# A change to a kernel

A Trainium2 kernel in Tile for eight cores. Each change is traced through the code before it is run; then its result is given, and at the end why.

## The inputs

From the reference program:

~~~python
kernel_name = 'mk_early_fusion_d1_tok_img1024_r4_447c3b'
~~~

The reference program's inputs, by name, type and shape, before any split over the cores:

~~~text
x: bfloat16 [16, 512, 256, 4]
txt: bfloat16 [16, 128, 256]
L0_tok_weight: bfloat16 [256, 4]
L0_tok_weighted_sum: bfloat16 [256, 256]
L0_attn_ln_g: bfloat16 [256]
L0_attn_ln_b: bfloat16 [256]
L0_attn_Wq: bfloat16 [256, 256]
L0_attn_bq: bfloat16 [256]
L0_attn_Wk: bfloat16 [256, 256]
L0_attn_bk: bfloat16 [256]
L0_attn_Wv: bfloat16 [256, 256]
L0_attn_bv: bfloat16 [256]
L0_attn_Wo: bfloat16 [256, 256]
L0_attn_bo: bfloat16 [256]
L0_ffn_router_w: bfloat16 [8, 256]
L0_ffn_w1: bfloat16 [8, 256, 1024]
L0_ffn_b1: bfloat16 [8, 1024]
L0_ffn_w2: bfloat16 [8, 1024, 256]
L0_ffn_b2: bfloat16 [8, 256]
~~~

## The kernel

This version passes the check below.

~~~python
import numpy as np
import concourse.bass as bass
import concourse.tile as tile
from concourse import mybir
from concourse.replica_groups import get_dma_mask_from_physical, logical_to_physical_core_id
AF = mybir.ActivationFunctionType
ALU = mybir.AluOpType
AX = mybir.AxisListType
F32 = mybir.dt.float32
BF = mybir.dt.bfloat16
F16 = mybir.dt.float16
I32 = mybir.dt.int32
U32 = mybir.dt.uint32
PSUM = bass.MemoryType.PSUM
DRAM = bass.MemoryType.DRAM
ENG = mybir.EngineType
NC = 8
NG = 3
TILES = ((("t", 0), ("t", 1), ("x", 0), ("x", 1)), (("x", 2), ("x", 3), ("x", 4), ("x", 5)), (("x", 6), ("x", 7)))
TT = tuple(len(t) for t in TILES)
TM = max(TT)
NF = 2
FT = (((0, 0), (0, 1), (0, 2), (0, 3), (1, 0), (1, 1)), ((1, 2), (1, 3), (2, 0), (2, 1)))
FN = tuple(len(t) for t in FT)
R = 256
E = 8
EPS = 1e-5
CAP = 1920.0
MAGIC = float(0x5F3759DF)
def input_shard_spec():
    ax = ("core_a", "core_b", "hbm")
    return {"x": (None, ax, None, None), "txt": (None, ax, None)}
def _consts():
    p = np.arange(128)
    t, b = p // 16, p % 16
    cols = {}
    cols["negid"] = -np.eye(128)
    cols["lstr"] = p[:, None] < p[None, :]
    cols["ones"] = np.ones((128, 128))
    cols["sb"] = b[:, None] == b[None, :]
    cols["st"] = (b[:, None] == b[None, :]) & (t[:, None] < t[None, :])
    cols["ind"] = b[:, None] == np.arange(16)[None, :]
    lb = np.zeros((128, 128))
    lb[0:16] = np.arange(16)[:, None] < b[None, :]
    bt = np.zeros((128, 128))
    bt[0:16] = np.arange(16)[:, None] == b[None, :]
    cols["lb"] = lb
    cols["bt"] = bt
    cols["hm"] = p[:, None] // 16 == np.arange(8)[None, :]
    names, off, parts = {}, 0, []
    for k, v in cols.items():
        names[k] = (off, v.shape[1])
        off += v.shape[1]
        parts.append(v.astype(np.float32))
    packed = np.concatenate(parts, 1).astype(np.float32)
    cm = np.zeros((8, 16, 8), np.float32)
    for c in range(8):
        cm[c] = (np.arange(8) < c)[None, :]
    return names, packed, cm.reshape(8, 128)
def kernel(tc, ins, outs):
    nc = tc.nc
    out = outs[0]
    names, packed, cmt = _consts()
    d_packed = nc.inline_tensor(packed.astype(np.float16), name="c_packed")
    d_ident = nc.inline_tensor(np.eye(128, dtype=np.float16), name="c_ident")
    d_cm = nc.inline_tensor(cmt, name="c_cm")
    from contextlib import ExitStack
    with ExitStack() as st:
        W = st.enter_context(tc.tile_pool(name="w", bufs=1))
        WE = st.enter_context(tc.tile_pool(name="we", bufs=1))
        A = st.enter_context(tc.tile_pool(name="a", bufs=1))
        L = st.enter_context(tc.tile_pool(name="l", bufs=2))
        PT = st.enter_context(tc.tile_pool(name="pt", bufs=2, space=PSUM))
        PM = st.enter_context(tc.tile_pool(name="pm", bufs=3, space=PSUM))
        FM = st.enter_context(tc.tile_pool(name="fm", bufs=3, space=PSUM))
        DR = st.enter_context(tc.tile_pool(name="dr", bufs=1, space=DRAM))
        nc.scalar.preload_act_table_set("exp_and_others")
        ident = W.tile([128, 128], F16, name="ident")
        nc.scalar.dma_start(ident[:], d_ident[:, :])
        identb = W.tile([128, 128], BF, name="identb")
        nc.vector.tensor_copy(identb[:], ident[:])
        x = ins["x"]
        txt = ins["txt"]
        xt = {}
        def load_tile(g, j, eng):
            a = j % 2
            kind, n = TILES[g][j - a]
            t0 = 8 * n
            if kind == "x":
                t = L.tile([128, 1024], BF, name="xin", bufs=8)
                eng.dma_start(t[:], x[:, t0:t0 + 16, :, :].rearrange("b (t a) i d -> a t b (i d)", a=2)[a])
            else:
                t = L.tile([128, 256], BF, name="junk")
                eng.dma_start(t[:], txt[:, t0:t0 + 16, :].rearrange("b (t a) d -> a t b d", a=2)[a])
            xt[g, j] = t
        wsum = W.tile([128, 2, 256], BF, name="wsum")
        wtk = W.tile([128, 2, 4], BF, name="wtk")
        nc.sync.dma_start(wsum[:], ins["L0_tok_weighted_sum"][:, :].rearrange("(k p) i -> p k i", p=128))
        nc.scalar.dma_start(wtk[:], ins["L0_tok_weight"][:, :].rearrange("(k p) d -> p k d", p=128))
        for j in (2, 3, 0, 1):
            load_tile(0, j, nc.sync if j % 2 == 0 else nc.scalar)
        QBs = [[W.tile([128, 8, 128 * TM], F16, name=f"QB{i}{m}") for m in range(2)] for i in range(2)]
        def zero(eng, t, n):
            for f in range(0, n, 2 * 2304):
                eng.memset(t[:, f:min(n, f + 2 * 2304)].bitcast(F32), 0.0)
        zero(nc.gpsimd, QBs[0][1][:].rearrange("p a b -> p (a b)"), 4096)
        cst = W.tile([128, packed.shape[1]], F16, name="cst")
        nc.gpsimd.dma_start(cst[:], d_packed[:, :])
        cn = {k: cst[:, o:o + n] for k, (o, n) in names.items()}
        vec = W.tile([16, 128], BF, name="vec")
        for i, nm in enumerate(["ln_g", "ln_b", "bq", "bk", "bv"]):
            nc.gpsimd.dma_start(vec[2 * i:2 * i + 2, :], ins["L0_attn_" + nm][:].rearrange("(k f) -> k f", k=2))
        wqkvo = {}
        for i, nm in enumerate("qkvo"):
            t = L.tile([128, 2, 256], BF, name="ys", bufs=4)
            (nc.scalar if i % 2 == 0 else nc.sync).dma_start(t[:], ins["L0_attn_W" + nm][:, :].rearrange("(k p) e -> p k e", p=128))
            wqkvo[nm] = t
        for g in (1, 2):
            for j in range(TT[g]):
                load_tile(g, j, nc.sync)
        rw = W.tile([8, 256], BF, name="rw")
        nc.gpsimd.dma_start(rw[:], ins["L0_ffn_router_w"][:, :])
        bo = W.tile([1, 256], BF, name="bo")
        nc.gpsimd.dma_start(bo[:], ins["L0_attn_bo"][:].rearrange("(a f) -> a f", a=1))
        KMs = [W.tile([128, 2, 2, 1152], F16, name=f"KM{i}") for i in range(2)]
        V1 = [W.tile([128, TT[g], 16, 17], F16, name=f"V1{g}") for g in range(NG)]
        zero(nc.vector, KMs[0][:].rearrange("p a b c -> p (a b c)"), 4608)
        for g in range(NG):
            nc.gpsimd.memset(V1[g][:, :, :, 16:17], 1.0)
        zero(nc.gpsimd, KMs[1][:].rearrange("p a b c -> p (a b c)"), 4608)
        zero(nc.gpsimd, QBs[1][1][:].rearrange("p a b -> p (a b)"), 4096)
        sel = W.tile([128, TM, 256], F16, name="sel")
        nc.gpsimd.tensor_copy(sel[:], ident[:, 1:1 + TM].unsqueeze(2).to_broadcast([128, TM, 256]))
        cTs = [W.tile([128, 128], F16, name=f"cT{g}") for g in range(NG)]
        for t in cTs:
            nc.gpsimd.memset(t[:], 0.0)
        b12 = W.tile([128, 1280], BF, name="b12")
        nc.gpsimd.memset(b12[:].bitcast(F32), 0.0)
        nc.gpsimd.dma_start(b12[0:8, 0:1024], ins["L0_ffn_b1"][:, :])
        nc.gpsimd.dma_start(b12[0:8, 1024:1280], ins["L0_ffn_b2"][:, :])
        pid = nc.sync.partition_id()
        cmask = W.tile([16, 8], F32, name="cmask")
        nc.sync.dma_start(cmask[:], d_cm[bass.ds(pid, 1), :].rearrange("a (p f) -> (a p) f", p=16))
        wex = {}
        def load_w(e, w, gate=None):
            w1v = w[:, 0:2048].rearrange("p (k f) -> p k f", k=2)
            w2v = w[:, 2048:4096].rearrange("p (c d) -> p c d", c=8)
            if gate is not None:
                nc.vector.tensor_copy(w[:, 2047:2049], gate)
            nc.sync.dma_start(w1v, ins["L0_ffn_w1"][e, :, :].rearrange("(k p) f -> p k f", p=128))
            nc.sync.dma_start(w2v, ins["L0_ffn_w2"][e, :, :].rearrange("(c p) d -> p c d", p=128))
            wex[e] = (w1v, w2v)
        for e in range(2):
            load_w(e, WE.tile([128, 4096], BF, name=f"wx{e}"))
        islot = W.tile([128, E * R // 2], F16, name="islot")
        nc.gpsimd.iota(islot[:], pattern=[[1, E * R // 2]], base=0, channel_multiplier=0, allow_small_or_imprecise_dtypes=True)
        rev = W.tile([128, 8], F32, name="rev")
        nc.gpsimd.iota(rev[:], pattern=[[-1, 8]], base=8, channel_multiplier=0, allow_small_or_imprecise_dtypes=True)
        yTs = [W.tile([128, 2, R], BF, name=f"yT{i}") for i in range(2)]
        for t in yTs:
            nc.gpsimd.memset(t[:], 0.0)
        hm = W.tile([128, 8], F32, name="hm")
        w2a = L.tile([128, 2, 256, 4], F16, name="hT")
        for k in range(2):
            nc.vector.tensor_tensor(
                w2a[:, k, :, :], wsum[:, k, :].unsqueeze(2).to_broadcast([128, 256, 4]),
                wtk[:, k, :].unsqueeze(1).to_broadcast([128, 256, 4]), ALU.mult)
        w2t = L.tile([128, 8, 256], F16, name="hT")
        for k in range(2):
            pt = FM.tile([128, 8, 128], F16, name="fm")
            for c in range(8):
                nc.tensor.transpose(pt[:, c, :], w2a[:, k, :, :].rearrange("p i d -> p (i d)")[:, 128 * c:128 * c + 128], ident[:])
            nc.scalar.copy(w2t[:, :, 128 * k:128 * k + 128], pt[:])
        bias = W.tile([128, 3, 2], F32, name="bias")
        bq4 = W.tile([128, 2], F32, name="bq4")
        woh = W.tile([128, 2, 256], F16, name="woh")
        rwT = W.tile([128, 2, 8], F16, name="rwT")
        wf = {}
        def prep():
            nc.vector.tensor_copy(hm[:], cn["hm"])
            pt = FM.tile([128, 16], BF, name="fm")
            nc.tensor.transpose(pt[:, 0:10], vec[0:10, :], identb[0:10, 0:10])
            vT = W.tile([128, 16], F32, name="vT")
            nc.vector.tensor_copy(vT[:, 0:10], pt[:, 0:10])
            vTb = W.tile([128, 16], BF, name="vTb")
            nc.vector.tensor_copy(vTb[:, 0:10], pt[:, 0:10])
            for nm in "qkv":
                t = W.tile([128, 2, 256], F16, name="wf" + nm)
                for k in range(2):
                    nc.vector.tensor_scalar(out=t[:, k, :], in0=wqkvo[nm][:, k, :], scalar1=vT[:, k:k + 1], scalar2=None, op0=ALU.mult)
                wf[nm] = t
            pb = FM.tile([128, 8], F32, name="fm")
            for ni, nm in enumerate("qkv"):
                for m in range(2):
                    for k in range(2):
                        nc.tensor.matmul(pb[:, 2 * ni + m:2 * ni + m + 1], lhsT=wqkvo[nm][:, k, 128 * m:128 * m + 128],
                                         rhs=vTb[:, 2 + k:3 + k], start=(k == 0), stop=(k == 1))
            nc.vector.tensor_tensor(bias[:].rearrange("p a b -> p (a b)"), pb[:, 0:6], vT[:, 4:10], ALU.add)
            nc.vector.tensor_scalar(out=bq4[:], in0=bias[:, 0, :], scalar1=0.25, scalar2=None, op0=ALU.mult)
            bvh = W.tile([128, 2], F16, name="bvh")
            nc.vector.tensor_copy(bvh[:], bias[:, 2, :])
            nc.vector.tensor_copy(woh[:], wqkvo["o"][:])
            yield
            pbo = FM.tile([1, 256], F32, name="fm")
            for m in range(2):
                nc.tensor.matmul(pbo[:], lhsT=bvh[:, m:m + 1], rhs=woh[:, m, :], start=(m == 0), stop=(m == 1))
            bof = W.tile([1, 256], F16, name="bof")
            nc.vector.tensor_tensor(bof[:], pbo[:], bo[:], ALU.add)
            nc.gpsimd.tensor_copy(sel[0:1, :, :], bof[:].unsqueeze(1).to_broadcast([1, TM, 256]))
            pt = FM.tile([128, 2, 8], BF, name="fm")
            for k in range(2):
                nc.tensor.transpose(pt[:, k, :], rw[:, 128 * k:128 * k + 128], identb[0:8, 0:8])
            nc.vector.tensor_copy(rwT[:], pt[:])
            yield
        lgj = W.tile([128, sum(FN), 8], F32, name="lgj")
        cpj = W.tile([128, sum(FN)], F32, name="cpj")
        cntl = W.tile([16, NF, 2, 8], F32, name="cntl")
        nc.gpsimd.memset(cntl[:], 0.0)
        yd = [DR.tile([E * R, 256], BF, name=f"yd{g}") for g in range(NF)]
        rb2 = W.tile([128, 4096], BF, name="rb2")
        rbuf = {}
        st_g = [dict() for _ in range(NG)]
        st_f = [dict() for _ in range(NF)]
        X3 = [A.tile([128, FN[f], 256], BF, name=f"x3b{f}") for f in range(NF)]
        PLG = [A.tile([128, FN[f], 8], F32, name=f"plg{f}") for f in range(NF)]
        def fkind(f, i):
            c, j = FT[f][i]
            return TILES[c][j]
        def rsqrt(eng, y, v, n):
            t = L.tile([128, n], F32, name=f"nt{n}")
            eng.tensor_scalar(out=y.bitcast(I32), in0=v.bitcast(I32), scalar1=-0.5, scalar2=MAGIC, op0=ALU.mult, op1=ALU.add)
            for _ in range(2):
                if eng is nc.vector:
                    eng.scalar_tensor_tensor(out=t[:], in0=y, scalar=-0.5, in1=y, op0=ALU.mult, op1=ALU.mult)
                    eng.tensor_tensor(t[:], t[:], v, ALU.mult)
                    eng.scalar_tensor_tensor(out=y, in0=t[:], scalar=1.5, in1=y, op0=ALU.add, op1=ALU.mult)
                else:
                    eng.tensor_tensor(t[:], y, y, ALU.mult)
                    eng.tensor_tensor(t[:], t[:], v, ALU.mult)
                    eng.tensor_scalar(out=t[:], in0=t[:], scalar1=-0.5, scalar2=1.5, op0=ALU.mult, op1=ALU.add)
                    eng.tensor_tensor(y, y, t[:], ALU.mult)
        def chain(g):
            S = st_g[g]
            T = TT[g]
            NP = T // 2
            N = 128 * T
            def mmt(shape, dt):
                return FM.tile(shape, dt, name="fm") if S.get("alt") else PM.tile(shape, dt, name="mm")
            def trt(shape, dt):
                return FM.tile(shape, dt, name="fm") if S.get("alt") else PT.tile(shape, dt, name="tr")
            h = A.tile([128, T, 256], F16, name=f"h{g}")
            stt = A.tile([128, T, 6], F32, name=f"st{g}")
            mv = A.tile([128, T, 2], F32, name=f"mv{g}")
            for j in range(T):
                if TILES[g][j][0] == "t":
                    nc.vector.tensor_copy(h[:, j, :], xt[g, j][:])
                    nc.vector.bn_stats(stt[:, j, :], xt[g, j][:])
                else:
                    pt = trt([128, 8, 128], BF)
                    for c in range(8):
                        nc.tensor.transpose(pt[:, c, :], xt[g, j][:, 128 * c:128 * c + 128], identb[:])
                    xT = L.tile([128, 8, 128], BF, name="xT")
                    if j % 2 == 0 and g == 0:
                        nc.vector.tensor_copy(xT[:], pt[:])
                    else:
                        nc.scalar.copy(xT[:], pt[:])
                    ph = mmt([128, 256], F32)
                    for c in range(8):
                        nc.tensor.matmul(ph[:], lhsT=xT[:, c, :], rhs=w2t[:, c, :], start=(c == 0), stop=(c == 7))
                    nc.vector.bn_stats(stt[:, j, :], ph[:])
                    nc.scalar.copy(h[:, j, :], ph[:])
                nc.vector.bn_aggr(mv[:, j, :], stt[:, j, :])
                yield "tok"
            ve = A.tile([128, 2, T], F32, name=f"ve{g}")
            eng = nc.vector if g == 0 else nc.gpsimd
            eng.tensor_scalar(out=ve[:, 1, :], in0=mv[:, :, 1], scalar1=1.0 + EPS, scalar2=EPS * EPS, op0=ALU.mult, op1=ALU.add)
            eng.tensor_scalar(out=ve[:, 0, :], in0=mv[:, :, 1], scalar1=EPS, scalar2=None, op0=ALU.add)
            rr = A.tile([128, 2, T], F32, name=f"rr{g}")
            rsqrt(eng, rr[:].rearrange("p a b -> p (a b)"), ve[:].rearrange("p a b -> p (a b)"), 2 * T)
            yield "ln1"
            zT = A.tile([128, 2, N], F16, name=f"zT{g % 2}")
            for pr_ in range(NP):
                z = L.tile([128, 2, 256], F16, name="z")
                for u in range(2):
                    i = 2 * pr_ + u
                    nc.vector.tensor_scalar(out=z[:, u, :], in0=h[:, i, :], scalar1=mv[:, i, 0:1], scalar2=rr[:, 1, i:i + 1], op0=ALU.subtract, op1=ALU.mult)
                pt = trt([128, 2, 256], F16)
                for u in range(2):
                    for k in range(2):
                        nc.tensor.transpose(pt[:, k, 128 * u:128 * u + 128], z[:, u, 128 * k:128 * k + 128], ident[:])
                if pr_ == 0:
                    nc.vector.tensor_copy(zT[:, :, 256 * pr_:256 * pr_ + 256], pt[:])
                else:
                    nc.scalar.copy(zT[:, :, 256 * pr_:256 * pr_ + 256], pt[:])
                yield "z"
            qT = A.tile([128, 2, N], F16, name=f"qT{g % 2}")
            QB = [QBs[g % 2][m][:, :, 0:N] for m in range(2)]
            S["QB"] = QB
            for m in (1, 0):
                for c0 in range(0, N, 512):
                    cw = min(512, N - c0)
                    pi = mmt([128, cw], F32)
                    for k in range(2):
                        nc.tensor.matmul(pi[:], lhsT=wf["q"][:, k, 128 * m:128 * m + 128], rhs=zT[:, k, c0:c0 + cw], start=(k == 0), stop=(k == 1))
                    nc.scalar.activation(qT[:, m, c0:c0 + cw], pi[:], AF.Identity, scale=0.25, bias=bq4[:, m:m + 1])
                for hh in range(8):
                    if m == 0 and g < 2:
                        nc.vector.tensor_scalar(out=QB[0][:, hh, :], in0=qT[:, m, :], scalar1=hm[:, hh:hh + 1], scalar2=None, op0=ALU.mult)
                    else:
                        nc.sync.dma_start(QB[m][16 * hh:16 * hh + 16, hh, :], qT[16 * hh:16 * hh + 16, m, :])
                yield "q"
            cc6 = L.tile([128, 8], F16, name="cc6")
            nc.gpsimd.memset(cc6[:], 1.0)
            nc.vector.scalar_tensor_tensor(out=cc6[:, 1:1 + T], in0=mv[:, :, 0], scalar=-1.0, in1=rr[:, 0, :], op0=ALU.mult, op1=ALU.mult)
            r1p = A.tile([128, T], F32, name=f"r1p{g}")
            nc.vector.tensor_scalar(out=r1p[:], in0=rr[:, 0, :], scalar1=1.0, scalar2=None, op0=ALU.add)
            sm2 = A.tile([128, 2, T], F32, name=f"sm2{g}")
            mn2 = A.tile([128, T], F32, name=f"mn2{g}")
            def keys(p_):
                KM = KMs[p_ % 2]
                for m in range(2):
                    pk = mmt([128, 256], F32)
                    for k in range(2):
                        nc.tensor.matmul(pk[:], lhsT=wf["k"][:, k, 128 * m:128 * m + 128], rhs=zT[:, k, 256 * p_:256 * p_ + 256], start=(k == 0), stop=(k == 1))
                    dg = KM[:, m, :, :].rearrange("p a (j c) -> p a j c", c=144)[:, :, :, 0:16]
                    src = pk[:].rearrange("p (a j b) -> p a j b", a=2, j=8)
                    nc.scalar.activation(dg, src, AF.Identity, bias=bias[:, 1, m:m + 1])
            def vals(p_):
                pv = mmt([128, 2, 256], F32)
                for u in range(2):
                    a = 2 * p_ + u
                    for k in range(2):
                        nc.tensor.matmul(pv[:, u, :], lhsT=zT[:, k, 128 * a:128 * a + 128], rhs=wf["v"][:, k, :], start=(k == 0), stop=(k == 1))
                nc.scalar.copy(V1[g][:, 2 * p_:2 * p_ + 2, :, 0:16], pv[:].rearrange("p u (h d) -> p u h d", h=16))
            keys(0)
            yield "k"
            r2 = A.tile([128, T], F32, name=f"r2{g}")
            def pair(p_):
                sl = slice(2 * p_, 2 * p_ + 2)
                KM = KMs[p_ % 2]
                ps = mmt([128, 2, 2, 128], F32)
                for u in range(2):
                    a = 2 * p_ + u
                    for m in range(2):
                        for j in range(8):
                            nc.tensor.matmul(ps[:, u, m, :].rearrange("p (h s) -> p h s", h=8), lhsT=KM[:, m, u, 128 * j:128 * j + 128],
                                             rhs=QB[m][:, :, 128 * a + 16 * j:128 * a + 16 * j + 16], start=(j == 0 and m == 0 and u == 0), stop=(j == 7), skip_group_check=True)
                sc = L.tile([128, 4, 128], F16, name="sc")
                nc.scalar.copy(sc[:], ps[:].rearrange("p u m c -> p (u m) c"))
                if p_ + 1 < NP:
                    keys(p_ + 1)
                yield "s1"
                pt = trt([128, 4, 128], F16)
                for um in range(4):
                    nc.tensor.transpose(pt[:, um, :], sc[:, um, :], ident[:])
                vals(p_)
                mx = L.tile([128, 4, 8], F16, name="mx")
                nc.vector.tensor_reduce(mx[:], pt[:].rearrange("p m (t q) -> p m t q", t=8), axis=AX.X, op=ALU.max)
                mxb = L.tile([128, 4, 8, 16], F16, name="mxb")
                nc.vector.tensor_copy(mxb[:], mx[:].unsqueeze(3).to_broadcast([128, 4, 8, 16]))
                yield "s2a"
                for um in range(4):
                    nc.tensor.matmul(ps[:, um // 2, um % 2, :], lhsT=mxb[:, um, :, :].rearrange("p t q -> p (t q)"), rhs=cn["negid"], start=False, stop=True, skip_group_check=True)
                Ex = L.tile([128, 2, 16, 16], F16, name="Ex")
                nc.scalar.activation(Ex[:], ps[:].rearrange("p u m (h s) -> p u (m h) s", h=8), AF.Exp)
                EB = L.tile([128, 2, 16, 128], F16, name="EB")
                for t in range(8):
                    if t < 6:
                        nc.vector.tensor_scalar(out=EB[:, :, :, 16 * t:16 * t + 16], in0=Ex[:], scalar1=hm[:, t:t + 1], scalar2=None, op0=ALU.mult)
                    else:
                        nc.scalar.activation(EB[:, :, :, 16 * t:16 * t + 16], Ex[:], AF.Copy, scale=hm[:, t:t + 1])
                if p_ == 0:
                    pt = trt([8, 128], F16)
                    nc.tensor.transpose(pt[:], cc6[:], ident[:])
                    nc.vector.tensor_copy(cTs[g][0:8, :], pt[:])
                yield "s2b"
                on = L.tile([128, 2, 16, 16], F16, name="on")
                for u in range(2):
                    a = 2 * p_ + u
                    po = mmt([128, 16, 17], F32)
                    for hh in range(16):
                        nc.tensor.matmul(po[:, hh, :], lhsT=EB[:, u, hh, :], rhs=V1[g][:, a, hh, :], start=True, stop=True)
                    rc = L.tile([128, 16], F32, name="rc")
                    nc.vector.reciprocal(rc[:], po[:, :, 16])
                    nc.vector.tensor_tensor(on[:, u], po[:, :, 0:16], rc[:].unsqueeze(2).to_broadcast([128, 16, 16]), ALU.mult)
                yield "o1"
                pt = trt([128, 2, 2, 128], F16)
                for u in range(2):
                    for m in range(2):
                        nc.tensor.transpose(pt[:, u, m, :], on[:, u].rearrange("p h d -> p (h d)")[:, 128 * m:128 * m + 128], ident[:])
                oT = L.tile([128, 2, 2, 128], F16, name="oT")
                nc.scalar.copy(oT[:], pt[:])
                yield "o2a"
                pw = mmt([128, 2, 256], F32)
                for u in range(2):
                    a = 2 * p_ + u
                    nc.tensor.matmul(pw[:, u, :], lhsT=cTs[g][:], rhs=sel[:, a, :], start=True, stop=False)
                    for m in range(2):
                        nc.tensor.matmul(pw[:, u, :], lhsT=oT[:, u, m, :], rhs=woh[:, m, :], start=False, stop=(m == 1))
                for u in range(2):
                    a = 2 * p_ + u
                    nc.vector.scalar_tensor_tensor(out=h[:, a, :], in0=h[:, a, :], scalar=r1p[:, a:a + 1], in1=pw[:, u, :], op0=ALU.mult, op1=ALU.add, accum_out=sm2[:, 0, a:a + 1])
                for u in range(2):
                    a = 2 * p_ + u
                    junk = L.tile([128, 256], BF, name="junk")
                    nc.scalar.activation(junk[:], h[:, a, :], AF.Square, accum_out=sm2[:, 1, a:a + 1])
                yield "o2b"
                ve2 = L.tile([128, 2], F32, name="ve2")
                eng = nc.gpsimd if g == 0 else nc.vector
                eng.tensor_scalar(out=mn2[:, sl], in0=sm2[:, 0, sl], scalar1=1.0 / 256, scalar2=None, op0=ALU.mult)
                eng.tensor_scalar(out=ve2[:], in0=sm2[:, 1, sl], scalar1=1.0 / 256, scalar2=EPS, op0=ALU.mult, op1=ALU.add)
                msq = L.tile([128, 2], F32, name="msq")
                eng.tensor_tensor(msq[:], mn2[:, sl], mn2[:, sl], ALU.mult)
                eng.tensor_tensor(ve2[:], ve2[:], msq[:], ALU.subtract)
                rsqrt(eng, r2[:, sl], ve2[:], 2)
                yield "x0"
                x3 = L.tile([128, 2, 256], F16, name="x3")
                for u in range(2):
                    i = 2 * p_ + u
                    nc.vector.tensor_scalar(out=x3[:, u, :], in0=h[:, i, :], scalar1=mn2[:, i:i + 1], scalar2=r2[:, i:i + 1], op0=ALU.subtract, op1=ALU.mult)
                f, i0 = next((f, FT[f].index((g, 2 * p_))) for f in range(NF) if (g, 2 * p_) in FT[f])
                nc.gpsimd.tensor_copy(X3[f][:, i0:i0 + 2, :], x3[:])
                yield "x1a"
                pt = trt([128, 2, 2, 128], F16)
                for u in range(2):
                    for k in range(2):
                        nc.tensor.transpose(pt[:, u, k, :], x3[:, u, 128 * k:128 * k + 128], ident[:])
                x3T = L.tile([128, 2, 2, 128], F16, name="x3T")
                nc.scalar.copy(x3T[:], pt[:])
                yield "x1b"
                pl = mmt([128, 2, 8], F32)
                for u in range(2):
                    for k in range(2):
                        nc.tensor.matmul(pl[:, u, :], lhsT=x3T[:, u, k, :], rhs=rwT[:, k, :], start=(k == 0), stop=(k == 1))
                nc.vector.tensor_copy(PLG[f][:, i0:i0 + 2, :], pl[:])
                yield "x1c"
            S["pair"] = pair
            S["h"] = h
            yield "ready"
        def route(g):
            S = st_f[g]
            T = FN[g]
            plg = PLG[g]
            def mmt(shape, dt):
                return PM.tile(shape, dt, name="mm")
            revb = rev[:].unsqueeze(1).to_broadcast([128, T, 8])
            mxl = L.tile([128, T], F32, name=f"mxl{g}")
            nc.vector.tensor_reduce(mxl[:], plg[:], axis=AX.X, op=ALU.max)
            mxlb = mxl[:].unsqueeze(2).to_broadcast([128, T, 8])
            oh = L.tile([128, T, 8], F32, name=f"oh0{g}")
            nc.vector.tensor_tensor(oh[:], plg[:], mxlb, ALU.is_equal)
            nc.vector.tensor_tensor(oh[:], oh[:], revb, ALU.mult)
            am = L.tile([128, T], F32, name=f"am{g}")
            nc.vector.tensor_reduce(am[:], oh[:], axis=AX.X, op=ALU.max)
            ohb = A.tile([128, T, 8], F16, name=f"ohb{g}")
            nc.vector.tensor_tensor(ohb[:], revb, am[:].unsqueeze(2).to_broadcast([128, T, 8]), ALU.is_equal)
            lg = lgj[:, sum(FN[:g]):sum(FN[:g + 1]), :]
            nc.vector.tensor_tensor(lg, plg[:], mxlb, ALU.subtract)
            pr = mmt([128, T + 1, 8], F32)
            nc.tensor.matmul(pr[:, 0:T, :], lhsT=cn["lstr"], rhs=ohb[:], start=True, stop=False, skip_group_check=True)
            for sh in range(1, T + 1):
                nc.tensor.matmul(pr[:, sh:T + 1, :], lhsT=cn["ones"], rhs=ohb[:, 0:T + 1 - sh, :], start=False, stop=(sh == T), skip_group_check=True)
            ne = A.tile([128, 8], I32, name=f"ne{g}")
            nc.vector.tensor_scalar(out=ne[:], in0=pr[:, T, :], scalar1=1.0, scalar2=float(R), op0=ALU.max, op1=ALU.min)
            es = L.tile([128, T], F32, name=f"es{g}")
            nc.vector.tensor_scalar(out=es[:], in0=am[:], scalar1=-float(R), scalar2=8.0 * R, op0=ALU.mult, op1=ALU.add)
            rk8 = L.tile([128, T, 8], F32, name=f"rk8{g}")
            rk = L.tile([128, T], F32, name=f"rk{g}")
            nc.vector.tensor_tensor(rk8[:], pr[:, 0:T, :], ohb[:], ALU.mult)
            nc.vector.tensor_reduce(rk[:], rk8[:], axis=AX.X, op=ALU.add)
            sid2 = A.tile([128, 2, T], F32, name=f"sid2{g}")
            nc.vector.tensor_scalar(out=sid2[:, 0, :], in0=rk[:], scalar1=float(R) - 0.5, scalar2=8192.0, op0=ALU.is_ge, op1=ALU.mult)
            nc.vector.tensor_tensor(rk[:], es[:], rk[:], ALU.add)
            nc.vector.tensor_tensor(sid2[:, 0, :], sid2[:, 0, :], rk[:], ALU.add)
            nc.vector.tensor_scalar(out=sid2[:, 1, :], in0=sid2[:, 0, :], scalar1=-4.0 * R, scalar2=None, op0=ALU.add)
            sidu = A.tile([128, T], U32, name=f"sidu{g}")
            nc.vector.tensor_copy(sidu[:], sid2[:, 0, :])
            S["ne"], S["sid2"], S["sidu"], S["ohb"], S["lg"] = ne, sid2, sidu, ohb, lg
            pc = mmt([16, 2, 8], F32)
            for sg, kind in enumerate("xt"):
                js = [j for j in range(T) if fkind(g, j)[0] == kind]
                for j in js:
                    nc.tensor.matmul(pc[:, sg, :], lhsT=cn["ind"], rhs=ohb[:, j, :], start=(j == js[0]), stop=(j == js[-1]))
                if js:
                    nc.vector.tensor_copy(cntl[:, g, sg, :], pc[:, sg, :])
        def chosen(g0, g1):
            t0, t1 = sum(FN[:g0]), sum(FN[:g1])
            lg = lgj[:, t0:t1, :]
            nc.scalar.activation(lg, lg, AF.Tanh, scale=0.5)
            dn = L.tile([128, t1 - t0, 8], F32, name=f"dn{t0}")
            nc.vector.tensor_scalar(out=dn[:], in0=lg, scalar1=-1.0, scalar2=1.0, op0=ALU.mult, op1=ALU.add)
            nc.vector.reciprocal(dn[:], dn[:])
            nc.vector.scalar_tensor_tensor(out=lg, in0=lg, scalar=1.0, in1=dn[:], op0=ALU.add, op1=ALU.mult)
            cp = cpj[:, t0:t1]
            nc.vector.tensor_reduce(cp, lg, axis=AX.X, op=ALU.add)
            nc.vector.reciprocal(cp, cp)
            for g in range(g0, g1):
                st_f[g]["cp"] = cpj[:, sum(FN[:g]):sum(FN[:g + 1])]
        wide = []
        def ffn(g, order):
            S = st_f[g]
            T = FN[g]
            ne = S["ne"]
            x3 = X3[g]
            Pc = {}
            def build_p(hf):
                for i in range(T):
                    P = L.tile([128, 4, R], BF, name="xin", bufs=8)
                    nc.vector.tensor_scalar(out=P[:].rearrange("p e r -> p (e r)"), in0=islot[:], scalar1=S["sid2"][:, hf, i:i + 1], scalar2=None, op0=ALU.is_equal)
                    Pc[hf, i] = P
            def dispatch(n):
                e = order[n]
                if n == 2:
                    build_p(1)
                rv = nc.tensor.value_load(ne[0:1, e:e + 1])
                sr = nc.tensor.shape_register(e)
                nc.tensor.move_shape([sr], [[(1, rv)]])
                ra = nc.scalar.value_load(ne[0:1, e:e + 1])
                sa = nc.scalar.shape_register(e)
                nc.scalar.move_shape([sa], [[(1, ra), (R, 2)]])
                sb = nc.tensor.shape_register(8 + e)
                nc.tensor.move_shape([sb], [[(0, rv)]])
                px = FM.tile([128, 2, R], F32, name="fm") if not wide else PM.tile([128, 2, R], F32, name="mm")
                for k in range(2):
                    for i in range(T):
                        nc.tensor.matmul(px[:, k, :].shape_from_register(sr), lhsT=x3[:, i, 128 * k:128 * k + 128],
                                         rhs=Pc[e // 4, i][:, e % 4, :].shape_from_register(sr), start=(i == 0), stop=(i == T - 1))
                xs = L.tile([128, 2, R], BF, name="xs")
                nc.scalar.activation(xs[:].shape_from_register(sa), px[:].shape_from_register(sa), AF.Copy)
                return e, xs, sr, sb, sa
            def flush(e, yT):
                pt = FM.tile([128, 2, 256], BF, name="fm") if not wide else PT.tile([128, 2, 256], BF, name="tr")
                for s in range(2):
                    for k in range(2):
                        nc.tensor.transpose(pt[:, s, 128 * k:128 * k + 128], yT[:, k, 128 * s:128 * s + 128], identb[:])
                ys = L.tile([128, 2, 256], BF, name="ys", bufs=4)
                nc.scalar.copy(ys[:], pt[:])
                nc.sync.dma_start(yd[g][R * e:R * e + R, :].rearrange("(s p) d -> p s d", p=128), ys[:])
            def mm1(e, xs, sr, sb, sa, hT, h4):
                w1t = wex[e][0]
                for q in (2 * h4, 2 * h4 + 1):
                    ph = FM.tile([128, 2, R], F32, name="fm")
                    for cc in range(2):
                        c = 2 * q + cc
                        o = ph[:, cc, :].shape_from_register(sr)
                        nc.tensor.matmul(o, lhsT=b12[:, 128 * c:128 * c + 128], rhs=identb[:, e:e + 1].to_broadcast([128, R]).shape_from_register(sb), start=True, stop=False)
                        for k in range(2):
                            nc.tensor.matmul(o, lhsT=w1t[:, k, 128 * c:128 * c + 128], rhs=xs[:, k, :].shape_from_register(sr), start=False, stop=(k == 1))
                    nc.scalar.activation(hT[:, 2 * q:2 * q + 2, :].shape_from_register(sa), ph[:].shape_from_register(sa), AF.Gelu)
            def mm2(n, e, sr, sb, sa, hT):
                w2e = wex[e][1]
                py = FM.tile([128, 2, R], F32, name="fm") if not wide else PM.tile([128, 2, R], F32, name="mm")
                for k in range(2):
                    o = py[:, k, :].shape_from_register(sr)
                    nc.tensor.matmul(o, lhsT=b12[:, 1024 + 128 * k:1152 + 128 * k], rhs=identb[:, e:e + 1].to_broadcast([128, R]).shape_from_register(sb), start=True, stop=False)
                    for c in range(8):
                        nc.tensor.matmul(o, lhsT=w2e[:, c, 128 * k:128 * k + 128], rhs=hT[:, c, :].shape_from_register(sr), start=False, stop=(c == 7))
                yT = yTs[n % 2]
                nc.scalar.activation(yT[:].shape_from_register(sa), py[:].shape_from_register(sa), AF.Copy)
                return (e, yT)
            build_p(0)
            yield
            cur = dispatch(0)
            yield
            prev = None
            for n in range(8):
                e, xs, sr, sb, sa = cur
                hT = L.tile([128, 8, R], BF, name="hT")
                mm1(e, xs, sr, sb, sa, hT, 0)
                if prev is not None:
                    pend = mm2(*prev)
                mm1(e, xs, sr, sb, sa, hT, 1)
                yield
                if n < 7:
                    cur = dispatch(n + 1)
                if prev is not None:
                    flush(*pend)
                prev = (n, e, sr, sb, sa, hT)
                yield
            flush(*mm2(*prev))
            yg = A.tile([128, T, 256], BF, name=f"x3b{g}")
            for i in range(T):
                nc.gpsimd.indirect_dma_start(out=yg[:, i, :], out_offset=None, in_=yd[g][:, :],
                                             in_offset=bass.IndirectOffsetOnAxis(ap=S["sidu"][:, i:i + 1], axis=0))
            S["yg"] = yg
        cnta = W.tile([16, NC, 16 * NF], F32, name="cnta")
        allb = W.tile([128, 8], F16, name="allb")
        nc.gpsimd.memset(allb[:], 0.0)
        base = W.tile([128, NF, 2, 8], F16, name="base")
        nc.gpsimd.memset(base[:], 0.0)
        def exchange():
            with tc.collective(replica_groups=[list(range(8))], shared_outs=[cnta[:]], sems=1) as cc:
                (rv,) = cc.sems
                inc = cc.remote_dma_broadcast_einops(cnta[:], cntl[:].rearrange("p a b e -> p (a b e)"), remote_sem=rv, repeat="R p f -> S p R f")
                cc.wait_inc(rv, inc, acquire=[cnta[:]])
            tot = W.tile([16, 2, 8, NC], F32, name="tot")
            v = cnta[:].rearrange("p c (g s e) -> p g s e c", g=NF, s=2)
            nc.vector.tensor_tensor(tot[:], v[:, 0], v[:, 1], ALU.add)
            for g in range(2, NF):
                nc.vector.tensor_tensor(tot[:], tot[:], v[:, g], ALU.add)
            sm = W.tile([16, 2, 8], F32, name="sm")
            nc.vector.tensor_reduce(sm[:], tot[:], axis=AX.X, op=ALU.add)
            nc.vector.tensor_tensor(allb[0:16, :], sm[:, 0, :], sm[:, 1, :], ALU.add)
            nc.vector.tensor_tensor(tot[:].rearrange("p s e c -> p (s e) c"), tot[:].rearrange("p s e c -> p (s e) c"),
                                    cmask[:].unsqueeze(1).to_broadcast([16, 16, 8]), ALU.mult)
            pre = W.tile([16, 2, 8], F32, name="pre")
            nc.vector.tensor_reduce(pre[:], tot[:], axis=AX.X, op=ALU.add)
            nc.vector.tensor_tensor(pre[:, 1, :], pre[:, 1, :], sm[:, 0, :], ALU.add)
            nc.vector.tensor_copy(base[0:16, 0, :, :], pre[:])
            for g in range(1, NF):
                nc.vector.tensor_tensor(base[0:16, g, :, :], base[0:16, g - 1, :, :], cntl[:, g - 1, :, :], ALU.add)
            for g in range(NF):
                S = st_f[g]
                T = FN[g]
                ohb = S["ohb"]
                pq = PM.tile([128, T, 8], F32, name="mm")
                nc.tensor.matmul(pq[:], lhsT=cn["st"], rhs=ohb[:], start=True, stop=False, skip_group_check=True)
                for kind in "xt":
                    js = [j for j in range(T) if fkind(g, j)[0] == kind]
                    if js:
                        for i0 in js[::2]:
                            nc.tensor.matmul(pq[:, i0, :], lhsT=cn["st"], rhs=ohb[:, i0 + 1, :], start=False, stop=False, skip_group_check=True)
                            nc.tensor.matmul(pq[:, i0 + 1, :], lhsT=cn["st"], rhs=ohb[:, i0, :], start=False, stop=False, skip_group_check=True)
                            nc.tensor.matmul(pq[:, i0 + 1, :], lhsT=ident[:], rhs=ohb[:, i0, :], start=False, stop=False, skip_group_check=True)
                            for i2 in range(js[0], i0):
                                for i in (i0, i0 + 1):
                                    nc.tensor.matmul(pq[:, i, :], lhsT=cn["sb"], rhs=ohb[:, i2, :], start=False, stop=False, skip_group_check=True)
                for i in range(T):
                    sg = 0 if fkind(g, i)[0] == "x" else 1
                    nc.tensor.matmul(pq[:, i, :], lhsT=cn["lb"], rhs=allb[:], start=False, stop=False, skip_group_check=True)
                    nc.tensor.matmul(pq[:, i, :], lhsT=cn["bt"], rhs=base[:, g, sg, :], start=False, stop=True, skip_group_check=True)
                q8 = L.tile([128, T, 8], F32, name=f"q8{g}")
                nc.vector.tensor_tensor(q8[:], pq[:], ohb[:], ALU.mult)
                gt = A.tile([128, T], F32, name=f"gt{g}")
                nc.vector.tensor_reduce(gt[:], q8[:], axis=AX.X, op=ALU.add)
                nc.vector.tensor_scalar(out=gt[:], in0=gt[:], scalar1=CAP - 0.5, scalar2=None, op0=ALU.is_lt)
                S["gt"] = gt
        def combine(g):
            S = st_f[g]
            nc.vector.tensor_tensor(S["gt"][:], S["gt"][:], S["cp"], ALU.mult)
            for i in range(FN[g]):
                nc.vector.scalar_tensor_tensor(out=S["yg"][:, i, :], in0=S["yg"][:, i, :], scalar=S["gt"][:, i:i + 1], in1=st_g[FT[g][i][0]]["h"][:, FT[g][i][1], :], op0=ALU.mult, op1=ALU.add)
        def send(cc, g):
            fin = st_f[g]["yg"]
            rv = cc.sems[sum(FN[:g]) // 2:sum(FN[:g + 1]) // 2]
            for arm in tc.SwitchCoreId([ENG.Pool], n=128):
                r = arm.logical % 8
                dst = logical_to_physical_core_id(arm.logical - r)
                mask = get_dma_mask_from_physical(arm.pa.phys, dst)
                pa = type(arm.pa).from_phys(dst, node_id=arm.node_id_4)
                for p_ in range(FN[g] // 2):
                    cc.remote_dma(rbuf[g][p_][:, r, :, :], fin[:, 2 * p_:2 * p_ + 2, :], remote_sem=rv[p_],
                                  pid=pa.pnc, routing_id=pa.rid, dma_engine_mask=mask)
                if r == 0:
                    n = 0
                    for q in range(8):
                        src = logical_to_physical_core_id(arm.logical + q)
                        n += bin(get_dma_mask_from_physical(src, arm.pa.phys)).count("1")
                    for p_ in range(FN[g] // 2):
                        cc.wait_inc(rv[p_], n, acquire=[rbuf[g][p_]])
        def store(g, engs, ps):
            qs = [{ENG.SP: nc.sync, ENG.Activation: nc.scalar, ENG.Pool: nc.gpsimd}[e] for e in engs]
            for arm in tc.SwitchCoreId(engs, n=128):
                if arm.logical % 8 == 0:
                    for p_ in ps:
                        kind, n0 = fkind(g, 2 * p_)
                        for r in range(8):
                            p0 = 64 * r + 8 * n0 if kind == "x" else 512 + 16 * r + 8 * n0
                            eng = qs[r % len(engs)]
                            eng.dma_start(out[:, p0:p0 + 16, :].rearrange("b (t a) d -> t b (a d)", a=2), rbuf[g][p_][:, r, :, :].rearrange("p a d -> p (a d)"))
        def go(it, n=99):
            for _ in range(n):
                if next(it, StopIteration) is StopIteration:
                    return
        def until(it, *tags):
            while True:
                t = next(it, None)
                if t is None or t in tags:
                    return
        ch = [chain(g) for g in range(NG)]
        pp_ = prep()
        for g in range(1, NG):
            st_g[g]["alt"] = True
        go(ch[0], 4)
        go(pp_, 1)
        go(ch[0], 1)
        go(ch[0], 2)
        go(ch[1], 1)
        go(ch[0], 2)
        go(pp_)
        go(ch[0], 2)
        go(ch[1], 3)
        hooks = {0: [(1, 3)], 1: [(1, 2), (2, 1)], 2: [(1, 2), (2, 2)], 3: [(2, 2)], 4: [(2, 1)], 5: [(2, 2)]}
        starts = [0, 1, 3, 4, 6]
        pairs = [(0, 0), (0, 1), (1, 0), (1, 1), (2, 0)]
        live = {}
        first = 13
        fr = None
        for rd in range(0, 16):
            if rd == 1:
                for e in range(2, 4):
                    load_w(e, WE.tile([128, 4096], BF, name=f"wx{e}"), st_g[0]["QB"][1][:, 0, 0:2])
            if rd == first:
                for g in range(1, NG):
                    st_g[g]["alt"] = False
                chosen(0, 1)
                fr = ffn(0, [0, 1, 2, 3, 4, 5, 6, 7])
                go(fr, 1)
            for i, (g, p) in enumerate(pairs):
                k = rd - starts[i]
                if k == 0:
                    live[i] = st_g[g]["pair"](p)
                if 0 <= k < 10:
                    go(live[i], 1)
                if k == 9 and i in (2, 4):
                    route(0 if i == 2 else 1)
            for (g, n) in hooks.get(rd, ()):
                go(ch[g], n)
            if fr is not None:
                go(fr, 2)
            if rd in (5, 7):
                for m in range(2):
                    load_w(4 + m + rd - 5, QBs[1 if rd == 5 else 0][m][:].rearrange("p a b -> p (a b)").bitcast(BF))
        wide.append(1)
        exchange()
        f1 = ffn(1, [0, 1, 2, 3, 4, 5, 6, 7])
        go(fr, 15)
        go(f1, 1)
        go(fr)
        v4 = lambda t: t.rearrange("p (r a d) -> p r a d", r=8, a=2)
        bufs = [v4(KMs[i][:].rearrange("p a b c -> p (a b c)")[:, 0:4096].bitcast(BF)) for i in range(2)]
        bufs += [v4(L.tile([128, 4096], BF, name="EB")[:]) for i in range(2)] + [v4(rb2[:])]
        rbuf[0], rbuf[1] = bufs[0:3], bufs[3:5]
        with tc.collective(replica_groups=[list(range(8))], shared_outs=bufs, sems=sum(FN) // 2) as cc:
            with tc.manual_schedule(engines={ENG.SP, ENG.DVE}):
                go(f1, 5)
                chosen(1, 2)
                go(f1, 2)
                combine(0)
                send(cc, 0)
                store(0, [ENG.Pool], [0])
                go(f1)
                store(0, [ENG.SP], [1, 2])
                combine(1)
                send(cc, 1)
                store(1, [ENG.SP, ENG.Activation, ENG.Pool], [0, 1])
~~~

## The check

Each version is built for the chip and then run in the instruction-level simulator with its race detector on. The run must end, and the outputs must be finite and agree with the reference within bounds. A version can fail by a data race, a semaphore race, a deadlock, NaN or inf, wrong values, a read of memory that it has not written, or a refusal by the build. The simulator fills memory that was never written with NaN and refuses most reads of bytes that still belong to an earlier tile. Tile gives a tile its slot at its first write; tiles of one tag take their slots in the order in which the code first writes them, while other ready work may be reordered; a deadlock over slots is found when the kernel is built.

## Change 1, to the kernel above

~~~diff
--- before.py
+++ after.py
@@ -23,6 +23,7 @@
 FT = (((0, 0), (0, 1), (0, 2), (0, 3), (1, 0), (1, 1)), ((1, 2), (1, 3), (2, 0), (2, 1)))
 FN = tuple(len(t) for t in FT)
 R = 256
+RC = R
 E = 8
 EPS = 1e-5
 CAP = 1920.0
@@ -156,6 +157,8 @@
         nc.gpsimd.iota(islot[:], pattern=[[1, E * R // 2]], base=0, channel_multiplier=0, allow_small_or_imprecise_dtypes=True)
         rev = W.tile([128, 8], F32, name="rev")
         nc.gpsimd.iota(rev[:], pattern=[[-1, 8]], base=8, channel_multiplier=0, allow_small_or_imprecise_dtypes=True)
+        spill = W.tile([128, max(FN)], F32, name="spill")
+        nc.gpsimd.iota(spill[:], pattern=[[128, max(FN)]], base=E * R, channel_multiplier=1, allow_small_or_imprecise_dtypes=True)
         yTs = [W.tile([128, 2, R], BF, name=f"yT{i}") for i in range(2)]
         for t in yTs:
             nc.gpsimd.memset(t[:], 0.0)
@@ -216,7 +219,7 @@
         cpj = W.tile([128, sum(FN)], F32, name="cpj")
         cntl = W.tile([16, NF, 2, 8], F32, name="cntl")
         nc.gpsimd.memset(cntl[:], 0.0)
-        yd = [DR.tile([E * R, 256], BF, name=f"yd{g}") for g in range(NF)]
+        yd = [DR.tile([E * R + 128 * FN[g], 256], BF, name=f"yd{g}") for g in range(NF)]
         rb2 = W.tile([128, 4096], BF, name="rb2")
         rbuf = {}
         st_g = [dict() for _ in range(NG)]
@@ -460,8 +463,11 @@
             nc.tensor.matmul(pr[:, 0:T, :], lhsT=cn["lstr"], rhs=ohb[:], start=True, stop=False, skip_group_check=True)
             for sh in range(1, T + 1):
                 nc.tensor.matmul(pr[:, sh:T + 1, :], lhsT=cn["ones"], rhs=ohb[:, 0:T + 1 - sh, :], start=False, stop=(sh == T), skip_group_check=True)
-            ne = A.tile([128, 8], I32, name=f"ne{g}")
-            nc.vector.tensor_scalar(out=ne[:], in0=pr[:, T, :], scalar1=1.0, scalar2=float(R), op0=ALU.max, op1=ALU.min)
+            ne = A.tile([128, 9], I32, name=f"ne{g}")
+            nc.vector.tensor_scalar(out=ne[:, 0:8], in0=pr[:, T, :], scalar1=1.0, scalar2=float(RC), op0=ALU.max, op1=ALU.min)
+            nm = L.tile([128, 1], F32, name=f"nm{g}")
+            nc.vector.tensor_reduce(nm[:], pr[:, T, :], axis=AX.X, op=ALU.max)
+            nc.vector.tensor_copy(ne[:, 8:9], nm[:])
             es = L.tile([128, T], F32, name=f"es{g}")
             nc.vector.tensor_scalar(out=es[:], in0=am[:], scalar1=-float(R), scalar2=8.0 * R, op0=ALU.mult, op1=ALU.add)
             rk8 = L.tile([128, T, 8], F32, name=f"rk8{g}")
@@ -469,9 +475,13 @@
             nc.vector.tensor_tensor(rk8[:], pr[:, 0:T, :], ohb[:], ALU.mult)
             nc.vector.tensor_reduce(rk[:], rk8[:], axis=AX.X, op=ALU.add)
             sid2 = A.tile([128, 2, T], F32, name=f"sid2{g}")
-            nc.vector.tensor_scalar(out=sid2[:, 0, :], in0=rk[:], scalar1=float(R) - 0.5, scalar2=8192.0, op0=ALU.is_ge, op1=ALU.mult)
+            ovf = L.tile([128, T], F32, name=f"ovf{g}")
+            spl = L.tile([128, T], F32, name=f"spl{g}")
+            nc.vector.tensor_scalar(out=ovf[:], in0=rk[:], scalar1=float(RC) - 0.5, scalar2=None, op0=ALU.is_ge)
             nc.vector.tensor_tensor(rk[:], es[:], rk[:], ALU.add)
-            nc.vector.tensor_tensor(sid2[:, 0, :], sid2[:, 0, :], rk[:], ALU.add)
+            nc.vector.tensor_tensor(spl[:], spill[:, 0:T], rk[:], ALU.subtract)
+            nc.vector.tensor_tensor(spl[:], spl[:], ovf[:], ALU.mult)
+            nc.vector.tensor_tensor(sid2[:, 0, :], rk[:], spl[:], ALU.add)
             nc.vector.tensor_scalar(out=sid2[:, 1, :], in0=sid2[:, 0, :], scalar1=-4.0 * R, scalar2=None, op0=ALU.add)
             sidu = A.tile([128, T], U32, name=f"sidu{g}")
             nc.vector.tensor_copy(sidu[:], sid2[:, 0, :])
@@ -578,11 +588,43 @@
                 prev = (n, e, sr, sb, sa, hT)
                 yield
             flush(*mm2(*prev))
+            yield
             yg = A.tile([128, T, 256], BF, name=f"x3b{g}")
             for i in range(T):
                 nc.gpsimd.indirect_dma_start(out=yg[:, i, :], out_offset=None, in_=yd[g][:, :],
                                              in_offset=bass.IndirectOffsetOnAxis(ap=S["sidu"][:, i:i + 1], axis=0))
             S["yg"] = yg
+        def dense(g):
+            S = st_f[g]
+            ne, x3 = S["ne"], X3[g]
+            rv = nc.values_load(ne[0:1, 8:9])
+            with tc.If(rv > RC):
+                for i in range(FN[g]):
+                    oh = L.tile([128, 8], F32, name="ohd")
+                    nc.vector.tensor_copy(oh[:], S["ohb"][:, i, :])
+                    pt = PM.tile([128, 2, 128], BF, name="mm")
+                    for k in range(2):
+                        nc.tensor.transpose(pt[:, k, :], x3[:, i, 128 * k:128 * k + 128], identb[:])
+                    xd = L.tile([128, 2, R], BF, name="xs")
+                    nc.scalar.copy(xd[:, :, 0:128], pt[:])
+                    acc = L.tile([128, 2, 256], BF, name="ys", bufs=4)
+                    nc.vector.memset(acc[:], 0.0)
+                    for e in range(8):
+                        w1t, w2e = wex[e]
+                        ob = identb[:, e:e + 1].to_broadcast([128, 128])
+                        hd = L.tile([128, 8, R], BF, name="hT")
+                        for c in range(8):
+                            ph = PM.tile([128, 128], F32, name="mm")
+                            nc.tensor.matmul(ph[:], lhsT=b12[:, 128 * c:128 * c + 128], rhs=ob, start=True, stop=False)
+                            for k in range(2):
+                                nc.tensor.matmul(ph[:], lhsT=w1t[:, k, 128 * c:128 * c + 128], rhs=xd[:, k, 0:128], start=False, stop=(k == 1))
+                            nc.scalar.activation(hd[:, c, 0:128], ph[:], AF.Gelu)
+                        py = PM.tile([128, 256], F32, name="mm")
+                        nc.tensor.matmul(py[:], lhsT=ob, rhs=b12[:, 1024:1280], start=True, stop=False)
+                        for c in range(8):
+                            nc.tensor.matmul(py[:], lhsT=hd[:, c, 0:128], rhs=w2e[:, c, :], start=False, stop=(c == 7))
+                        nc.vector.scalar_tensor_tensor(out=acc[:, 0, :], in0=py[:], scalar=oh[:, e:e + 1], in1=acc[:, 0, :], op0=ALU.mult, op1=ALU.add)
+                    nc.sync.dma_start(yd[g][E * R + 128 * i:E * R + 128 * i + 128, :], acc[:, 0, :])
         cnta = W.tile([16, NC, 16 * NF], F32, name="cnta")
         allb = W.tile([128, 8], F16, name="allb")
         nc.gpsimd.memset(allb[:], 0.0)
@@ -726,6 +768,8 @@
         f1 = ffn(1, [0, 1, 2, 3, 4, 5, 6, 7])
         go(fr, 15)
         go(f1, 1)
+        go(fr, 1)
+        dense(0)
         go(fr)
         v4 = lambda t: t.rearrange("p (r a d) -> p r a d", r=8, a=2)
         bufs = [v4(KMs[i][:].rearrange("p a b c -> p (a b c)")[:, 0:4096].bitcast(BF)) for i in range(2)]
@@ -739,6 +783,8 @@
                 combine(0)
                 send(cc, 0)
                 store(0, [ENG.Pool], [0])
+                go(f1, 9)
+                dense(1)
                 go(f1)
                 store(0, [ENG.SP], [1, 2])
                 combine(1)
~~~

### Trace

1. The diff, in order.
 - `RC = R` is a host constant, 256.
 - `spill` is a W tile [128, 6] F32 filled by a gpsimd iota.
 - `yd[g]` in DRAM grows from 2048 rows to 2048 + 128·FN[g], which is 2816 and 2560.
 - `ne` becomes [128, 9], column 8 holding the largest expert count through `nm` (tag nm{g}).
 - `ovf` and `spl` replace the 8192 offset in `sid2`.
 - `ffn` gains a `yield` between the last flush and the allocation of `yg`.
 - `dense(g)` is new: an all-engine register load, a `tc.If`, tags ohd, mm, xs, ys and hT, and a store into the spill rows.
 - The driver gains `go(fr, 1)` and `dense(0)` before `go(fr)`, and `go(f1, 9)` and `dense(1)` before `go(f1)`.

2. Spill index arithmetic. iota gives spill[p, i] = 2048 + 128·i + p. The last value is 2048 + 640 + 127 = 2815 for FN 6, inside 2816 rows; for FN 4 it is 2048 + 384 + 127 = 2559, inside 2560. All are exact in F32. With ovf 0, `spl` is 0 and sid2 equals es + rk as before. With ovf 1, sid2 = rk + (spill − rk) = spill. The half-1 index is spill − 1024 ≥ 1024, which matches nothing in `islot` (0 to 1023). For half 0 it is at least 2048, also no match. Closed.

3. The new route operands. `nm` reduces pr[:, T, :], a single PSUM input, into SBUF F32. `tensor_copy` casts it into ne column 8. Every partition of pr row T holds the full column sum from the `ones` matmuls, so partition 0 is right. Every `ne` column is written before a load. `pr` gains another DVE reader before the slot goes on, and the framework orders it. Closed.

4. Space. The additions are tens of bytes per slot: spill 24, ovf, spl, nm and ohd at most 32 each over two slots. The growth is small, so no sum is formed.

5. Generator position at `dense(0)`. Does the new `yield` really stop `fr` before `yg`? Yields in `ffn`: one after `build_p(0)`, one after `dispatch(0)`, two for each of n = 0 to 7, and the new one: 1 + 1 + 16 + 1 = 19. The twentieth `next` passes it, allocates `yg` and issues the gathers.
 Calls before the loop ends: at rd = 13 `go(fr, 1)` and `go(fr, 2)`, at rd = 14 `go(fr, 2)`, at rd = 15 `go(fr, 2)`, so 7. Then `go(fr, 15)` would bring the total to 22. Its twelfth call reaches yield 19 and its thirteenth runs to the end and raises StopIteration. So `fr` is exhausted before `go(f1, 1)`; the added `go(fr, 1)` and the later `go(fr)` do nothing. `dense(0)` is therefore traced after `yg`, not before.

6. What that does to slots. `X3[0]` is `A.tile(..., name="x3b0")` in pool A with bufs=1, and `yg` has the same tag `x3b0`. The order in the code is now: dispatch matmuls read X3[0]; `indirect_dma_start(out=yg[:, i, :] ...)` writes yg first; then `nc.tensor.transpose(pt[:, k, :], x3[:, i, ...])` in `dense(0)` reads X3[0] again. A release depends on all accessors, so yg's slot waits for those transposes.
 Could the scheduler place the If block before the gathers, since it needs nothing from yg? The block also holds `nc.sync.dma_start(yd[g][E * R + 128 * i: ...], acc[:, 0, :])`. The gathers read `yd[g][:, :]`, the whole tensor, earlier in the code, so this store has a write-after-read dependence on them. An If is scheduled as one unit with nothing from outside interleaved. The block waits for the gathers, the gathers wait for yg's slot, and the slot waits for the transposes inside the block. The cycle closes, whichever way the run-time condition would go.

7. Values, had it been built. For group 0 the 768 tokens over 8 experts average 96, so a count above 256 is not evident from the code. The branch may never be taken, but the slot cycle belongs to construction and does not depend on it.

8. Position at `dense(1)`. `f1` gets 1, 5, 2 and then 9 calls, 17 in all. Yields 1 and 2 come before the loop, and n = 7 gives yields 17 and 18. So `f1` stands just after mm1 of n = 7. The `hT` of n = 7 is written, and its reader `mm2(*prev)` comes only after `dense(1)`. X3[1] is still live and its yg is not yet made, so the fault of step 6 is absent here.

9. Tag hT at that point. The pool L gives this tag 2 slots. The tile of n = 6 is free after its mm2; the tile of n = 7 is live. `dense(1)` makes one `hd` of tag hT per (i, e), 4·8 = 32 tiles. The first takes the slot of n = 6; the block likely needs the slot of n = 7 as well, whose release needs mm2 of n = 7.
 Can that mm2 move ahead of the If? `wide` is set, so its `py` is `PM.tile(..., name="mm")`, and dense's `pt`, `ph` and `py` of tag mm are first written earlier in the code. The mm tag keeps that order, so mm2 cannot take its slot before the block. The second `hd` is inside the block. A second slot cycle, independent of the first.

10. Remaining places in `dense`. `py` of [128, 256] F32 is 1 KiB, and `ph` is 512 bytes, so each fits a bank. `pt` is BF like its input. The bias matmul with lhsT `ob` (broadcast column e) and rhs b12[:, 1024:1280] picks row e for every token. Weights of experts 4 to 7 sit in the QB tiles, which nothing later overwrites. `xd` columns 0 to 127 are written before they are read. `acc` is zeroed on DVE before accumulation. The operands are legal. How the builder treats an If inside `tc.collective` with `tc.manual_schedule` is not shown by the printed lines.

11. Weighing. Two cycles over slots appear: x3b0 between yg and the stale read in `dense(0)`, and hT and mm around `dense(1)`. Both hold on every schedule and are met when the kernel is built, before any simulated access could race or read NaN. A builder refusal over the If inside the manual schedule is a lesser possibility. The forecast is a deadlock found at build, with x3b0 the likeliest first.

Verdict before the run: it deadlocks (chance of passing: 4 in 100).

### Result

The version deadlocked.

~~~text
concourse.bass_interp.DeadlockException: Deadlock detected!
Tile fm_5134 (needed by I-5135, InstMatmult from kernel.py::556) is waiting for a slot of tag 'fm' (without tag= or offset=, a tile's tag is its name) of pool 'fm' (bufs=3); all of that tag's slots are held by fm_5110, fm_5118, fm_5126.
Tile x3b0_2484 (needed by I-2487, InstDMACopy from kernel.py::594) is waiting for a slot of tag 'x3b0' (without tag= or offset=, a tile's tag is its name) of pool 'a' (bufs=1); all of that tag's slots are held by x3b0_250.
If the tiles on a line above must be live at the same time, raise bufs= for their tag or give some of them another tag.
Core 0, ins I-2518, BassTileConditionalBlock from kernel.py::601 deadlocked waiting for instruction I-2502, InstDMACopy from kernel.py::594 to complete in instruction I-2518
Core 0, ins I-2518, BassTileConditionalBlock from kernel.py::601 deadlocked waiting for instruction I-2496, InstDMACopy from kernel.py::594 to complete in instruction I-2518
Core 0, ins I-5099, InstMatmult from kernel.py::536 deadlocked waiting for instruction I-5064, InstMatmult from kernel.py::623 to start in instruction I-5099
Core 0, ins I-5100, InstMatmult from kernel.py::536 deadlocked waiting for instruction I-5099, InstMatmult from kernel.py::536 to start in instruction I-5100
Core 0, ins I-5100, InstMatmult from kernel.py::536 deadlocked waiting for instruction I-5064, InstMatmult from kernel.py::623 to start in instruction I-5100
Core 0, ins I-5101, InstMatmult from kernels/tile_own_f
~~~

## Trying a fix

Steps 5 and 6 found it: x3b0_2484 waits for x3b0_250, while the If I-2518 waits for gathers I-2496 and I-2502. `dense(0)` must follow 19 calls of `fr`, before `yg`. Step 9's hT cycle needs 19 calls of `f1` too. The message is cut.

~~~diff
--- before.py
+++ after.py
@@ -767,5 +767,5 @@
         exchange()
         f1 = ffn(1, [0, 1, 2, 3, 4, 5, 6, 7])
-        go(fr, 15)
+        go(fr, 11)
         go(f1, 1)
         go(fr, 1)
@@ -784,5 +784,5 @@
                 send(cc, 0)
                 store(0, [ENG.Pool], [0])
-                go(f1, 9)
+                go(f1, 11)
                 dense(1)
                 go(f1)
~~~

Calls of `fr` become 7 + 11 + 1 = 19, and of `f1` 1 + 5 + 2 + 11 = 19. Each generator stops after its last flush and before `yg`, so X3, hT, xs and mm have no later reader or holder against the block, and the spill stores precede the gathers. No space is added. The remaining risk is the If inside the collective's manual schedule, whose handling no printed line shows; passing is somewhat likelier than not. Chance of passing: 64 in 100.

The patched version passed the check.

The run confirms, in the simulator and not on a chip, that `go(fr, 11)` with `go(fr, 1)`, and `go(f1, 11)`, clear the build. It cures the fault and keeps every part of the change, though the second hunk was not tested alone. Whether the branch of `dense` was taken is not shown. "must follow 19 calls" is too strong: after one call of `fr`, its `yg` is unwritten and it holds no `xs` or `hT` tile either, and the same goes for `f1`. Neither place was run.

## Why change 1 failed

The rule comes from the language's slot handling: a slot is released only after all accessors of its tile, and an If is scheduled as one unit. The dispatch matmuls waiting on the block and the `fm` line are likely a pile-up behind it. Before the change nothing read `X3[0]` once `yg` was written, so tag `x3b0` with `bufs=1` was enough.

On a chip. The build stops while the instructions are being ordered, so no program exists and nothing reaches a chip.

The trace in hindsight. Step 5 decided it by counting 7 earlier calls and 19 yields, and step 6 closed the loop through `x3b0` and the write-after-read on `yd`. The message confirms both edges.

Steps 8 and 9 named a second cycle, over `hT` in `dense(1)`. The message does not name it, and it was not run alone; the patched version moves `dense(1)` past the last `mm2` of `f1`. Step 10 left open whether an If may stand inside the manual schedule; the patched version keeps it there and builds, which settles that.

To carry over. When a block is added between steps of a generator, count the `next` calls already made and what each of them runs. Then check each tile that the block reads: if a newer tile that takes its slot is first written before the block in code order, that write waits for the block, and the build deadlocks when the block also waits for that write or for work behind it. Check too that each tile the block allocates can get a slot whose holder's last use does not itself have to wait for the block.
